# A change to a kernel

A Trainium2 kernel in Tile for eight cores. Each change is traced through the code before it is run; then its result is given, and at the end why.

## The inputs

From the reference program:

~~~python
kernel_name = 'mk_flamingo_gated_d2_seqx_r4_7fe27d'
~~~

The reference program's inputs, by name, type and shape, before any split over the cores:

~~~text
x: bfloat16 [32, 100, 256]
ctx_1024: bfloat16 [32, 361, 256]
g_xattn: bfloat16 [2]
g_ffn: bfloat16 [2]
L0_xattn_Q_weight: bfloat16 [256, 256]
L0_xattn_K_weight: bfloat16 [256, 256]
L0_xattn_V_weight: bfloat16 [256, 256]
L0_xattn_Q_A: bfloat16 [16, 256]
L0_xattn_Q_B: bfloat16 [256, 16]
L0_xattn_K_A: bfloat16 [16, 256]
L0_xattn_K_B: bfloat16 [256, 16]
L0_xattn_V_A: bfloat16 [16, 256]
L0_xattn_V_B: bfloat16 [256, 16]
L0_xattn_O_weight: bfloat16 [256, 256]
L0_ffn_gate_w: bfloat16 [8, 256]
L0_ffn_gate_b: bfloat16 [8]
L0_ffn_w1: bfloat16 [8, 1024, 256]
L0_ffn_b1: bfloat16 [8, 1024]
L0_ffn_w2: bfloat16 [8, 256, 1024]
L0_ffn_b2: bfloat16 [8, 256]
L1_ffn_w1: bfloat16 [1024, 256]
L1_ffn_b1: bfloat16 [1024]
L1_ffn_w2: bfloat16 [256, 1024]
L1_ffn_b2: bfloat16 [256]
L1_ffn_gamma: bfloat16 [256]
L1_ffn_beta: bfloat16 [256]
~~~

## The kernel

This version passes the check below. Parts that the changes do not touch are left out, as marked.

~~~python
from contextlib import ExitStack
from concourse import mybir
import concourse.bass as bass
ET = mybir.EngineType
ALU = mybir.AluOpType
AF = mybir.ActivationFunctionType
AX = mybir.AxisListType
BF = mybir.dt.bfloat16
F16 = mybir.dt.float16
F32 = mybir.dt.float32
I32 = mybir.dt.int32
U32 = mybir.dt.uint32
CORES = ("core_a", "core_b", "hbm")
GROUPS = [list(range(8))]
T = 100
NB = 4
NT = T * NB
D = 256
H = 1024
NE = 8
KS = [(0, 128), (128, 128), (256, 105)]
SK = 361
EPS = 1e-5
RND = 1536.0
def input_shard_spec():
    return {
        "x": (CORES, None, None),
        "ctx_1024": (CORES, None, None),
        "L0_ffn_w1": (CORES, None, None),
        "L0_ffn_w2": (CORES, None, None),
        "L1_ffn_w1": (CORES, None),
        "L1_ffn_w2": (None, CORES),
    }
def kernel(tc, ins, outs):
    nc = tc.nc
    V, S, G, PE = nc.vector, nc.scalar, nc.gpsimd, nc.tensor
    with tc.sbuf_pool(name="sb", bufs=1) as sb, tc.sbuf_pool(name="wk", bufs=4) as wk:
# ... lines 38 to 40 left out
        ea = early.enter_context(tc.sbuf_pool(name="ea", bufs=1))
# ... lines 42 to 44 left out
        def tpsum(dt):
            n = 512 if dt == F32 else 1024
            return pT.tile([128, n], dt, name="tp", tag="tp")
        def mpsum():
            return pM.tile([128, 512], F32, name="mm", tag="mm")
        def apsum():
            return pA.tile([128, 512], F32, name="ac", tag="ac")
        order = ExitStack()
        order.enter_context(tc.manual_schedule(engines={ET.PE, ET.Pool, ET.DVE, ET.Activation}))
        onesb = sb.tile([128, 128], BF, name="onesb")
        V.memset(onesb[:], 1.0)
        idb = sb.tile([128, 128], BF, name="idb")
        G.affine_select(out=idb[:], in_=onesb[:], compare_op=ALU.is_equal, fill=0.0, base=0, pattern=[[1, 128]], channel_multiplier=-1)
        negh = sb.tile([128, 4], F32, name="negh")
        V.memset(negh[:], -0.5)
        onesf = sb.tile([128, 128], F32, name="onesf")
        V.memset(onesf[:], 1.0)
        cs = sb.tile([128, 33], F32, name="cs")
        V.memset(cs[:, 0:1], -200.0)
        xs = sb.tile([128, 2, 2 * NT], BF, name="xs")
        V.memset(xs[:, :, NT:2 * NT], 0.0)
        yTs = [sb.tile([128, 2, NT], BF, name=f"yT{i}") for i in range(3)]
        b1r = sb.tile([128, H], BF, name="b1r")
        hmT = [sb.tile([128, T], BF, name=f"hmT{i}") for i in range(3)]
        V.memset(b1r[:], 0.0)
        for t_ in hmT:
            V.memset(t_[:], 0.0)
        ld = nc.sync.dma_start
        xb = sb.tile([T, NB, D], BF, name="xb")
        w1n = ea.tile([128, 8, D], BF, name="w1n")
        w2n = ea.tile([128, 2, H], BF, name="w2n")
        w1s = ea.tile([128, D], BF, name="w1s")
        w2s = ea.tile([128, 2, 128], BF, name="w2s")
        cb = sb.tile([128, NB, 3, D], BF, name="cb")
        gts = sb.tile([128, 4], BF, name="gts")
        gw = sb.tile([8, D], BF, name="gw")
        gb = sb.tile([128, 8], BF, name="gb")
        b1n = sb.tile([8, H], BF, name="b1n")
        b2n = sb.tile([8, D], BF, name="b2n")
        gaB = sb.tile([128, D], BF, name="gaB")
        beB = sb.tile([128, D], BF, name="beB")
        b2B = sb.tile([128, D], BF, name="b2B")
        wqkvo, lA, lB = {}, {}, {}
        def load_w(n):
            if n != "O":
                lB[n] = ea.tile([128, 2, 16], BF, name="lB" + n)
                ld(out=lB[n][:], in_=ins[f"L0_xattn_{n}_B"].rearrange("(k p) r -> p k r", p=128))
                lA[n] = ea.tile([16, D], BF, name="lA" + n)
                ld(out=lA[n][:], in_=ins[f"L0_xattn_{n}_A"][:, :])
            wqkvo[n] = ea.tile([128, 2, D], BF, name="w" + n)
            ld(out=wqkvo[n][:], in_=ins[f"L0_xattn_{n}_weight"].rearrange("(k p) e -> p k e", p=128))
        load_w("Q")
        load_w("K")
        ld(out=xb[:], in_=ins["x"].rearrange("b t d -> t b d"))
        ld(out=w1n[:], in_=ins["L0_ffn_w1"][0].rearrange("(a p) d -> p a d", p=128))
        ld(out=gts[:, 0:2], in_=ins["g_xattn"][:].partition_broadcast(128))
        ld(out=gts[:, 2:4], in_=ins["g_ffn"][:].partition_broadcast(128))
        ld(out=w1s[:], in_=ins["L1_ffn_w1"][:, :])
        ld(out=w2s[:], in_=ins["L1_ffn_w2"].rearrange("(k p) h -> p k h", p=128))
        ld(out=w2n[:], in_=ins["L0_ffn_w2"][0].rearrange("(a p) d -> p a d", p=128))
        load_w("V")
        load_w("O")
        ld(out=gw[:], in_=ins["L0_ffn_gate_w"][:, :])
        ld(out=gb[:], in_=ins["L0_ffn_gate_b"][:].partition_broadcast(128))
        for t_, n in ((b1n, "L0_ffn_b1"), (b2n, "L0_ffn_b2")):
            ld(out=t_[:], in_=ins[n][:, :])
        ld(out=b1r[0:2, :], in_=ins["L1_ffn_b1"][:].partition_broadcast(2))
        for t_, n in ((gaB, "L1_ffn_gamma"), (beB, "L1_ffn_beta"), (b2B, "L1_ffn_b2")):
            ld(out=t_[:], in_=ins[n][:].partition_broadcast(128))
        for b in range(2):
            G.dma_start(out=cb[:, b, 0:2], in_=ins["ctx_1024"][b, 0:256].rearrange("(k p) e -> p k e", p=128))
        G.dma_start(out=cb[0:105, :, 2], in_=ins["ctx_1024"][:, 256:361].rearrange("b p e -> p b e"))
        for b in range(2, NB):
            G.dma_start(out=cb[:, b, 0:2], in_=ins["ctx_1024"][b, 0:256].rearrange("(k p) e -> p k e", p=128))
        def warm(n, pool=None):
            ps = (pool or apsum)()
            for _ in range(n):
                PE.matmul(ps[:, 0:128], onesb[:], onesb[:], start=True, stop=True)
        warm(24)
        wsend = ea.tile([128, 4, 1024], BF, name="wsend")
        wall = [sb.tile([128, 8, 1024], BF, name=f"wall{i}") for i in range(4)]
        asend = sb.tile([128, 2], F32, name="asend")
        aall = sb.tile([128, 8, 2], F32, name="aall")
        lsend = ea.tile([128, 512], BF, name="lsend")
        lw = sb.tile([128, 8, 512], BF, name="lw")
        mine = sb.tile([T, NB, D], BF, name="mine")
        coll = ExitStack()
        cc = coll.enter_context(tc.collective(replica_groups=GROUPS, shared_outs=[w[:] for w in wall] + [aall[:], lw[:]], sems=6))
        def send(dst, src, i):
            return cc.remote_dma_broadcast_einops(dst, src, remote_sem=cc.sems[i], repeat="R p f -> S p R f")
        xT = ea.tile([128, 2, NT], BF, name="xT")
        st = sb.tile([T, NB, 6], F32, name="bnst")
        mv0 = sb.tile([T, NB, 2], F32, name="mv0")
        r0 = sb.tile([T, NB], F32, name="r0")
        incs = [None] * 4
        def x_t(k):
            ps = tpsum(BF)
            for b in range(NB):
                PE.transpose(ps[:, b * T:(b + 1) * T], xb[:, b, k * 128:(k + 1) * 128], idb[0:T, 0:T])
            S.copy(xT[:, k], ps[:, 0:NT])
        def w1_part(half, cp):
            ps = tpsum(BF)
            for k in range(2):
                for i in range(4):
                    PE.transpose(ps[:, (k * 4 + i) * 128:(k * 4 + i + 1) * 128], w1n[:, half * 4 + i, k * 128:(k + 1) * 128], idb[:])
            cp(wsend[:, half], ps[:])
        def w2_part(dt_, cp):
            ps = tpsum(BF)
            for ht in range(8):
                PE.transpose(ps[:, ht * 128:(ht + 1) * 128], w2n[:, dt_, ht * 128:(ht + 1) * 128], idb[:])
            cp(wsend[:, 2 + dt_], ps[:])
        def send_w(i):
            incs[i] = send(wall[i][:], wsend[:, i], i)
        wc, lBT, lm = {}, {}, {}
        def lora_t(n):
            ps = tpsum(BF)
            for k in range(2):
                PE.transpose(ps[0:16, k * 128:(k + 1) * 128], lB[n][:, k], idb[:])
            lBT[n] = wk.tile([16, D], BF, name="lBT")
            S.copy(lBT[n][:], ps[0:16, 0:256])
        def lora_m(n):
            lm[n] = mpsum()
            for k in range(2):
                PE.matmul(lm[n][:, k * 256:(k + 1) * 256], idb[:], wqkvo[n][:, k], start=True, stop=False)
                PE.matmul(lm[n][:, k * 256:(k + 1) * 256], lBT[n][:, k * 128:(k + 1) * 128], lA[n][:, :], start=False, stop=True)
            wc[n] = ea.tile([128, 2, D], BF, name="wc" + n)
        def lora_q():
            m = lm["Q"]
            rs = wk.tile([128, 2], F32, name="rs")
            V.tensor_reduce(rs[:], m[:].rearrange("p (k e) -> p k e", k=2), AX.X, ALU.add)
            V.tensor_scalar(rs[:], rs[:], -1.0 / D, None, ALU.mult)
            for k in range(2):
                V.tensor_scalar(wc["Q"][:, k], m[:, k * 256:(k + 1) * 256], rs[:, k:k + 1], None, ALU.add)
        def lora_kv(n):
            S.copy(wc[n][:].rearrange("p k e -> p (k e)"), lm[n][:])
        def prod(dst, l, r):
            m = mpsum()
            for e in range(2):
                for f in range(2):
                    PE.matmul(m[:, e * 256:(e + 1) * 256], l[:, f, e * 128:(e + 1) * 128], r[:, f], start=(f == 0), stop=(f == 1))
            S.copy(dst[:].rearrange("p k e -> p (k e)"), m[:])
        cT = [ea.tile([128, 2, SK], BF, name=f"cT{b}") for b in range(NB)]
        def ctx_t(b, cp):
            ps = tpsum(BF)
            for e in range(2):
                for kt, (k0, kn) in enumerate(KS):
                    PE.transpose(ps[:, e * 512 + k0:e * 512 + k0 + kn], cb[0:kn, b, kt, e * 128:(e + 1) * 128], idb[0:kn, 0:kn])
            cp(cT[b][:], ps[:].rearrange("p (e k) -> p e k", e=2)[:, :, 0:SK])
        Mw = ea.tile([128, 2, D], BF, name="Mw")
        qm = ea.tile([128, 2, NT], BF, name="qm")
        r16 = sb.tile([T, NB], F32, name="r16")
        r16n = sb.tile([T, NB], F32, name="r16n")
        tg = sb.tile([128, 4], F32, name="tg")
        ss = sb.tile([T, NB], F32, name="ss")
        at = [ea.tile([T, SK], BF, name=f"at{b}") for b in range(NB)]
        sm = {}
        def qm_k(k, cp):
            m = mpsum()
            for e in range(2):
                PE.matmul(m[:, 0:NT], Mw[:, e, k * 128:(k + 1) * 128], xT[:, e], start=(e == 0), stop=(e == 1))
            cp(qm[:, k], m[:, 0:NT])
        def score(b):
            m = mpsum()
            for e in range(2):
                PE.matmul(m[0:T, 0:SK], qm[:, e, b * T:(b + 1) * T], cT[b][:, e], start=(e == 0), stop=(e == 1))
            mx = wk.tile([T, 1], F32, name="mx")
            V.tensor_reduce(mx[:], m[0:T, 0:SK], AX.X, ALU.max)
            V.tensor_tensor(mx[:], mx[:], r16n[:, b:b + 1], ALU.mult)
            S.activation(at[b][:], m[0:T, 0:SK], AF.Exp, bias=mx[:], scale=r16[:, b:b + 1], accum_out=ss[:, b:b + 1])
        def norm(b):
            sc = wk.tile([T, 1], F32, name="sc")
            V.reciprocal(sc[:], ss[:, b:b + 1])
            V.tensor_scalar(at[b][:], at[b][:], sc[:], tg[0:T, 0:1], ALU.mult, ALU.mult)
        def split(src, shape, name):
            hl = ea.tile([shape[0], 2] + shape[1:], BF, name=name)
            V.tensor_copy(hl[:, 0], src)
            V.tensor_tensor(hl[:, 1], src, hl[:, 0], ALU.subtract)
            return hl
        def gproj(l, r, name):
            m = mpsum()
            for f in range(2):
                for i in range(2):
                    for d in range(2):
                        PE.matmul(m[:, f * 8:(f + 1) * 8], l[:, d, f * 128:(f + 1) * 128], r[:, i, d], start=(i == 0 and d == 0), stop=(i == 1 and d == 1))
            return split(m[:, 0:16].rearrange("p (f e) -> p f e", f=2), [128, 2, 8], name)
        lora_t("Q")
        lora_t("K")
        lora_m("Q")
# ... lines 233 to 237 left out
        for b in range(NB):
            V.bn_stats(st[:, b], xb[:, b])
        prod(Mw, wc["Q"], wc["K"])
        warm(8)
        ctx_t(0, V.tensor_copy)
        for b in range(NB):
            V.bn_aggr(mv0[:, b], st[:, b])
        V.tensor_scalar(r0[:], mv0[:, :, 1], EPS, None, ALU.add)
        G.tensor_tensor(r0[:], r0[:], negh[0:T, :], ALU.pow)
        w1_part(0, S.copy)
        V.tensor_reduce(asend[:, 0:1], w1s[:], AX.X, ALU.add, apply_absolute_value=True)
        V.tensor_reduce(asend[:, 1:2], w2s[:].rearrange("p a b -> p (a b)"), AX.X, ALU.add, apply_absolute_value=True)
        qm_k(0, S.copy)
        qm_k(1, V.tensor_copy)
        V.tensor_scalar(r16[:], r0[:], 1.0 / 16, None, ALU.mult)
        V.tensor_scalar(r16n[:], r0[:], -1.0 / 16, None, ALU.mult)
        S.activation(tg[:], gts[:], AF.Tanh)
        ctx_t(1, S.copy)
        score(0)
        ctx_t(2, V.tensor_copy)
        score(1)
        ctx_t(3, S.copy)
        score(2)
        norm(0)
        score(3)
        w1_part(1, V.tensor_copy)
        idh = sb.tile([128, 128], F16, name="idh")
        for b in range(1, NB):
            norm(b)
        V.tensor_copy(idh[:], idb[:])
        hold = sb.tile([1, 8], F32, name="hold")
        inc_a = send(aall[:], asend[:], 4)
        G.tensor_scalar(hold[:], gb[0:1, :], 1.0, None, ALU.mult)
        send_w(0)
        send_w(1)
        lora_t("V")
        ps = tpsum(BF)
        for k in range(2):
            for f in range(2):
                PE.transpose(ps[:, (k * 2 + f) * 128:(k * 2 + f + 1) * 128], wqkvo["O"][:, f, k * 128:(k + 1) * 128], idb[:])
        woT = ea.tile([128, 2, D], BF, name="woT")
        S.copy(woT[:].rearrange("p k e -> p (k e)"), ps[:, 0:512])
        lora_m("V")
        lora_kv("V")
        gwc = ea.tile([8, D], F32, name="gwc")
        gws = sb.tile([8, 1], F32, name="gws")
        V.tensor_reduce(gws[:], gw[:], AX.X, ALU.add)
        V.tensor_scalar(gws[:], gws[:], -1.0 / D, None, ALU.mult)
        V.tensor_scalar(gwc[:], gw[:], gws[:], None, ALU.add)
        gwh = split(gwc[:], [8, D], "gwh")
        gT = ea.tile([128, 2, 2, 8], BF, name="gT")
        Nw = ea.tile([128, 2, D], BF, name="Nw")
        prod(Nw, wc["V"], woT)
        ps = tpsum(BF)
        for i in range(2):
            for k in range(2):
                PE.transpose(ps[:, (i * 2 + k) * 8:(i * 2 + k + 1) * 8], gwh[:, i, k * 128:(k + 1) * 128], idb[0:8, 0:8])
        V.tensor_copy(gT[:].rearrange("p i k e -> p (i k e)"), ps[:, 0:32])
        w2_part(0, S.copy)
        uT = gproj(wqkvo["O"], gT, "uT")
        w2_part(1, S.copy)
        send_w(2)
        send_w(3)
        ng = gproj(wc["V"], uT, "ng")
        x1 = sb.tile([T, NB, D], BF, name="x1")
        xc = ea.tile([T, NB, D], BF, name="xc")
        s1 = sb.tile([T, NB], F32, name="s1")
        q1 = sb.tile([T, NB], F32, name="q1")
        nm1 = sb.tile([T, NB], F32, name="nm1")
        lgp = apsum()
        aT, ac = {}, {}
        def attn_a(b):
            ps = tpsum(BF)
            for kt, (k0, kn) in enumerate(KS):
                PE.transpose(ps[0:kn, kt * T:(kt + 1) * T], at[b][:, k0:k0 + kn], idb[0:T, 0:T])
            aT[b] = wk.tile([128, 3, T], BF, name="aT")
            V.tensor_copy(aT[b][:, 0:2].rearrange("p a b -> p (a b)"), ps[:, 0:2 * T])
            V.tensor_copy(aT[b][0:105, 2], ps[0:105, 2 * T:3 * T])
        def attn_b(b):
            m = mpsum()
            for e in range(2):
                for kt, (k0, kn) in enumerate(KS):
                    PE.matmul(m[:, e * T:(e + 1) * T], cb[0:kn, b, kt, e * 128:(e + 1) * 128], aT[b][0:kn, kt], start=(kt == 0), stop=(kt == 2))
            ac[b] = wk.tile([128, 2, T], BF, name="ac_")
            S.copy(ac[b][:].rearrange("p a b -> p (a b)"), m[:, 0:2 * T])
        def attn_c(b):
            m = mpsum()
            for e in range(2):
                PE.matmul(m[0:T, 0:D], ac[b][:, e], Nw[:, e], start=(e == 0), stop=(e == 1))
            n = 0
            for l, r in ((xT[:, :, b * T:(b + 1) * T], gT), (ac[b][:], ng)):
                for e in range(2):
                    PE.matmul(lgp[0:T, b * 16:(b + 1) * 16].rearrange("p (i e) -> p i e", i=2), l[:, e], r[:, :, e], start=(n == 0), stop=(n == 3))
                    n += 1
            V.scalar_tensor_tensor(out=x1[:, b], in0=m[0:T, 0:D], scalar=1.0, in1=xb[:, b], op0=ALU.mult, op1=ALU.add, accum_out=s1[:, b:b + 1])
            V.tensor_scalar(nm1[:, b:b + 1], s1[:, b:b + 1], -1.0 / D, None, ALU.mult)
        def attn_d(b):
            jk = wk.tile([T, D], BF, name="jk", bufs=2)
            S.activation(jk[:], x1[:, b], AF.Square, bias=nm1[:, b:b + 1], accum_out=q1[:, b:b + 1])
            S.activation(xc[:, b], x1[:, b], AF.Identity, bias=nm1[:, b:b + 1])
        mab = sb.tile([128, 2], F32, name="mab")
        sw = sb.tile([128, 2], F32, name="sw")
        qk = sb.tile([128, 2], F32, name="qk")
        asum = sb.tile([128, 2], F32, name="asum")
        qw = ea.tile([128, 2, D], BF, name="qw")
        l1 = {}
        def l1_a():
            cc.wait_inc(cc.sems[4], inc_a, acquire=[aall[:]])
            V.tensor_reduce(asum[:], aall[:].rearrange("p r c -> p c r"), AX.X, ALU.add)
            l1["m"] = mpsum()
            PE.matmul(l1["m"][:, 0:2], onesf[:], asum[:], start=True, stop=True)
        def l1_b():
            V.tensor_scalar(mab[:], l1["m"][:, 0:2], 1.0 / (H * D), EPS, ALU.mult, ALU.max)
            V.reciprocal(sw[:], mab[:])
            V.tensor_scalar(qw[:, 0], w1s[:], sw[:, 0:1], 192.0, ALU.mult, ALU.add)
            V.tensor_scalar(qw[:, 1], w2s[:].rearrange("p a b -> p (a b)"), sw[:, 1:2], 192.0, ALU.mult, ALU.add)
            V.tensor_scalar(qw[:], qw[:], 191.0, 193.0, ALU.max, ALU.min)
            V.tensor_scalar(qk[:], mab[:], tg[:, 3:4], None, ALU.mult)
        def l1_c():
            ps = tpsum(BF)
            for i in range(4):
                PE.transpose(ps[:, i * 128:(i + 1) * 128], qw[:, i // 2, (i % 2) * 128:(i % 2 + 1) * 128], idb[:])
            S.activation(lsend[:], ps[:, 0:512], AF.Copy, bias=-192.0)
        for i in range(NB + 2):
            if i < NB:
                attn_a(i)
            if 0 <= i - 1 < NB:
                attn_b(i - 1)
            if 0 <= i - 2 < NB:
                attn_c(i - 2)
                attn_d(i - 2)
            if i == 1:
                l1_a()
            if i == 2:
                l1_b()
                l1_c()
        inc_l = send(lw[:], lsend[:], 5)
        triu = sb.tile([128, 128], BF, name="triu")
        G.affine_select(out=triu[:], in_=onesb[:], compare_op=ALU.is_gt, fill=0.0, base=0, pattern=[[1, 128]], channel_multiplier=-1)
        iot8 = sb.tile([128, 8], F32, name="iot8")
        G.iota(iot8[:], [[1, 8]], base=0, channel_multiplier=0, allow_small_or_imprecise_dtypes=True)
        iotp = sb.tile([128, NT], BF, name="iotp")
        G.iota(iotp[:], [[1, NT]], base=-200, channel_multiplier=0, allow_small_or_imprecise_dtypes=True)
        r1 = sb.tile([T, NB], F32, name="r1")
        lg = sb.tile([T, NB, 8], F32, name="lg")
        lg4 = lgp[0:T, 0:64].rearrange("p (b i e) -> p b i e", b=NB, i=2)
        m8 = sb.tile([T, NB, 8], F32, name="m8")
        i8 = sb.tile([T, NB, 8], U32, name="i8")
        tg1 = sb.tile([128, 1], F32, name="tg1")
        Gm = sb.tile([128, NB, 2, D], BF, name="Gm")
        def gate_a(lo, hi):
            V.tensor_scalar(r1[:, lo:hi], q1[:, lo:hi], 1.0 / D, EPS, ALU.mult, ALU.add)
            G.tensor_tensor(r1[:, lo:hi], r1[:, lo:hi], negh[0:T, lo:hi], ALU.pow)
            V.tensor_copy(lg[:, lo:hi], lg4[:, lo:hi, 1])
            V.tensor_tensor(lg[:, lo:hi], lg[:, lo:hi], lg4[:, lo:hi, 0], ALU.add)
        def gate_b(lo, hi):
            V.tensor_tensor(lg[:, lo:hi], lg[:, lo:hi], r1[:, lo:hi].unsqueeze(2).to_broadcast([T, hi - lo, 8]), ALU.mult)
            V.tensor_tensor(lg[:, lo:hi], lg[:, lo:hi], gb[0:T].unsqueeze(1).to_broadcast([T, hi - lo, 8]), ALU.add)
            for b in range(lo, hi):
                V.max(out=m8[:, b], in_=lg[:, b])
            for b in range(lo, hi):
                V.max_index(out=i8[:, b], in_max=m8[:, b], in_values=lg[:, b])
        def gmat(b):
            m = mpsum()
            for d in range(2):
                for kt, (k0, kn) in enumerate(KS):
                    PE.matmul(m[:, d * 256:(d + 1) * 256], cb[0:kn, b, kt, d * 128:(d + 1) * 128], cb[0:kn, b, kt], start=(kt == 0), stop=(kt == 2))
            S.activation(Gm[:, b].rearrange("p a b -> p (a b)"), m[:], AF.Copy, scale=tg1[:])
        V.tensor_scalar(tg1[:], tg[:, 1:2], 1.0 / T, None, ALU.mult)
        gate_a(0, 3)
        gate_a(3, 4)
        gate_b(0, 3)
        for b in range(2):
            gmat(b)
        b1T = sb.tile([128, 10, 8], F32, name="b1T")
        ps = tpsum(BF)
# ... lines 414 to 419 left out
        warm(10)
        gate_b(3, 4)
        ex = sb.tile([T, NB, 8], F32, name="ex")
        i2 = sb.tile([T, NB, 2], F32, name="i2")
        es = sb.tile([T, NB], F32, name="es")
        w_ = sb.tile([T, NB], F32, name="w_")
        p1 = sb.tile([T, NB], F32, name="p1")
        oh = sb.tile([T, NE, NB], BF, name="oh")
        t1 = sb.tile([T, NE, NB], F32, name="t1")
        reg = sb.tile([1, 16], I32, name="reg")
        nn = sb.tile([1, 8], F32, name="nn")
        pos = sb.tile([T, NB], F32, name="pos")
        V.tensor_tensor(ex[:], m8[:], m8[:, :, 0:1].to_broadcast([T, NB, 8]), ALU.subtract)
        V.tensor_copy(i2[:], i8[:, :, 0:2])
        V.scalar_tensor_tensor(out=es[:], in0=ex[:, :, 1], scalar=-87.3, in1=i2[:, :, 1], op0=ALU.is_gt, op1=ALU.mult)
# ... lines 435 to 441 left out
        gd = sb.tile([1, 2], F32, name="gd")
# ... lines 443 to 456 left out
        V.tensor_tensor(p1[:], p1[:], r1[:], ALU.mult)
        V.tensor_scalar(reg[:, 8:16], c4, 200.0, None, ALU.add)
        V.tensor_tensor(w_[:], w_[:], p1[:], ALU.mult)
        Pw = ea.tile([T, NB, NT], BF, name="Pw")
        Pm = sb.tile([T, NB, NT], BF, name="Pm")
        for b in range(NB):
            V.tensor_scalar(Pw[:, b], iotp[0:T], pos[:, b:b + 1], w_[:, b:b + 1], ALU.is_equal, ALU.mult)
        _, nreg = nc.values_load_multi_w_load_instructions(reg[0:1, 0:8], engines=(ET.PE, ET.Activation, ET.DVE), min_val=1, max_val=NT, skip_runtime_bounds_check_because="token counts of one core, clamped to at least 1")
        _, oreg = nc.values_load_multi_w_load_instructions(reg[0:1, 8:16], engines=(ET.DVE, ET.Pool), min_val=0, max_val=NT, skip_runtime_bounds_check_because="a prefix sum of token counts of one core")
        shr = {}
        def shapes(e):
            for nm, eng in (("pe", PE), ("act", S), ("dve", V)):
                h = eng.shape_register(e)
                eng.move_shape([h], [[(1, nreg[e])]])
                shr[nm, e] = h
# ... lines 472 to 485 left out
        for t_ in yTs:
            G.memset(t_[:], 0.0)
        b2t = sb.tile([T, D], F32, name="b2t")
        PT = sb.tile([T, NB, NT], BF, name="PT")
        yc = sb.tile([128, 2, 2 * NT], BF, name="yc")
        xe, hT = {}, {}
        def dispatch(e):
            if not e:
                xe[e] = xs
                return
            xe[e] = wk.tile([128, 2, NT], BF, name="xe", tag="xe")
            V.tensor_copy(xe[e][:], xs[:, :, bass.ds(oreg[e], NT)])
        def mm1(e):
            hT[e] = wk.tile([128, 8, NT], BF, name="hT", tag="hT", bufs=2)
            for ht in range(8):
                half, i = divmod(ht, 4)
                m = pH.tile([128, 512], F32, name="mh", tag="mh")
                for k in range(2):
                    PE.matmul(m[:, 0:NT].shape_from_register(shr["pe", e]), wall[half][:, e, (k * 4 + i) * 128:(k * 4 + i + 1) * 128],
                              xe[e][:, k, 0:NT].shape_from_register(shr["pe", e]), start=(k == 0), stop=(k == 1))
                if ht in (1, 4, 6):
                    V.tensor_scalar(hT[e][:, ht].shape_from_register(shr["dve", e]), m[:, 0:NT].shape_from_register(shr["dve", e]), b1T[:, ht, e:e + 1], 0.0, ALU.add, ALU.max)
                else:
                    S.activation(hT[e][:, ht].shape_from_register(shr["act", e]), m[:, 0:NT].shape_from_register(shr["act", e]), AF.Relu, bias=b1T[:, ht, e:e + 1])
        def mm2(e):
            yT = yTs[e % 3]
            for dt_ in range(2):
                m = pY.tile([128, 512], F32, name="my", tag="my")
                for ht in range(8):
                    PE.matmul(m[:, 0:NT].shape_from_register(shr["pe", e]), wall[2 + dt_][:, e, ht * 128:(ht + 1) * 128],
                              hT[e][:, ht].shape_from_register(shr["pe", e]), start=(ht == 0), stop=(ht == 7))
                if dt_:
                    V.tensor_scalar(yT[:, dt_].shape_from_register(shr["dve", e]), m[:, 0:NT].shape_from_register(shr["dve", e]), b1T[:, 9, e:e + 1], None, ALU.add)
                else:
                    S.activation(yT[:, dt_].shape_from_register(shr["act", e]), m[:, 0:NT].shape_from_register(shr["act", e]), AF.Identity, bias=b1T[:, 8, e:e + 1])
                if e >= NE - 2:
                    V.tensor_copy(yc[:, dt_, bass.ds(oreg[e], NT)], yT[:, dt_])
            if e < NE - 2:
                G.tensor_copy(yc[:, :, bass.ds(oreg[e], NT)], yT[:])
        def wpsum():
            return pW.tile([128, 512], F32, name="wm", tag="wm")
        def perm(p):
            V.tensor_scalar(Pm[:, p], iotp[0:T], pos[:, p:p + 1], None, ALU.is_equal)
        def perm_t(p):
            ps = pY.tile([128, 1024], BF, name="my", tag="my")
            for b in range(NB):
                PE.transpose(ps[0:T, b * T:(b + 1) * T], Pm[:, b, p * T:(p + 1) * T], idb[0:T, 0:T])
            V.tensor_copy(PT[:, p], ps[0:T, 0:NT])
        dispatch(0)
        dispatch(1)
        for e in range(NE):
# ... lines 537 to 544 left out
            if e < 2:
                perm(2 * e)
                perm(2 * e + 1)
            elif e < 6:
                perm_t(e - 2)
        mm2(NE - 1)
        warm(12, wpsum)
        G.tensor_scalar(b2t[:], b2B[0:T], tg[0:T, 3:4], None, ALU.mult)
        cc.wait_inc(cc.sems[5], inc_l, acquire=[lw[:]])
        coll.close()
        ps2.close()
        early.close()
        la = late.enter_context(tc.sbuf_pool(name="la", bufs=1, reuse_waits="tile"))
        every = [la.tile([T, 8, D], BF, name=f"every{b}") for b in range(NB)]
# ... lines 559 to 563 left out
        ysb = la.tile([T, NB, D], BF, name="ysb")
# ... lines 565 to 570 left out
        x2 = la.tile([T, NB, D], BF, name="x2")
        x2c = la.tile([T, NB, D], BF, name="x2c")
        x3 = la.tile([T, NB, D], F32, name="x3")
        x3b = la.tile([T, NB, D], F32, name="x3b")
        stt = {n: sb.tile([T, NB], F32, name=n) for n in ("s2", "nm2", "q2_", "r2", "s3", "nm3", "q3", "r3")}
        def col(n, b):
            return stt[n][:, b:b + 1]
        def rstd(r, q, b):
            V.tensor_scalar(col(r, b), col(q, b), 1.0 / D, EPS, ALU.mult, ALU.add)
            G.tensor_tensor(col(r, b), col(r, b), negh[0:T, 0:1], ALU.pow)
        def chain(b):
            t = {}
            def x2_mm():
                t["m"] = mpsum()
                for p in range(NB):
                    PE.matmul(t["m"][0:T, 0:D], PT[:, p, b * T:(b + 1) * T], ysb[:, p], start=(p == 0), stop=(p == 3))
            def x2_res():
                V.scalar_tensor_tensor(out=x2[:, b], in0=t["m"][0:T, 0:D], scalar=tg[0:T, 2:3], in1=x1[:, b], op0=ALU.mult, op1=ALU.add, accum_out=col("s2", b))
                V.tensor_scalar(col("nm2", b), col("s2", b), -1.0 / D, None, ALU.mult)
                V.tensor_scalar(x2c[:, b], x2[:, b], col("nm2", b), None, ALU.add)
            def x2_tr():
                t["p"] = tpsum(BF)
                for k in range(2):
                    PE.transpose(t["p"][:, k * T:(k + 1) * T], x2c[:, b, k * 128:(k + 1) * 128], idb[0:T, 0:T])
            def x2_sq():
                jk = wk.tile([T, D], BF, name="jk", bufs=2)
                S.activation(jk[:], x2c[:, b], AF.Square, accum_out=col("q2_", b))
            def x2_cp():
                t["x2T"] = la.tile([128, 2, T], BF, name="x2T", bufs=3)
                S.copy(t["x2T"][:].rearrange("p k t -> p (k t)"), t["p"][:, 0:2 * T])
            def x2_rs():
                rstd("r2", "q2_", b)
            def x3_mm():
                t["m"] = mpsum()
                for k in range(2):
                    PE.matmul(t["m"][0:T, 0:D], t["x2T"][:, k], Gm[:, b, k], start=(k == 0), stop=(k == 1))
            def x3_res():
                V.scalar_tensor_tensor(out=x3[:, b], in0=t["m"][0:T, 0:D], scalar=col("r2", b), in1=x2[:, b], op0=ALU.mult, op1=ALU.add, accum_out=col("s3", b))
                V.tensor_scalar(col("nm3", b), col("s3", b), -1.0 / D, None, ALU.mult)
            def x3_sq():
                jk = wk.tile([T, D], BF, name="jk", bufs=2)
                S.activation(jk[:], x3[:, b], AF.Square, bias=col("nm3", b), accum_out=col("q3", b))
            def x3_c():
                t["h"] = la.tile([T, D], F32, name="h", bufs=3)
                S.activation(t["h"][:], x3[:, b], AF.Identity, bias=col("nm3", b))
            def x3_h():
                G.tensor_tensor(t["h"][:], t["h"][:], gaB[0:T], ALU.mult)
            def x3_rs():
                rstd("r3", "q3", b)
            def ln_q():
                h = t["h"]
                V.scalar_tensor_tensor(out=h[:], in0=h[:], scalar=col("r3", b), in1=beB[0:T], op0=ALU.mult, op1=ALU.add)
                am = t["am"] = wk.tile([T, 4], F32, name="am")
# ... lines 624 to 626 left out
                t["q"] = la.tile([T, D], F16, name="q", bufs=3)
                V.tensor_scalar(t["q"][:], h[:], am[:, 1:2], RND, ALU.mult, ALU.add)
                t["hm"] = wk.tile([T, 2], BF, name="hm")
# ... lines 630 to 632 left out
                G.tensor_tensor(am[:, 2:3], am[:, 0:1], mab[0:T, 0:1], ALU.mult)
            def q_tr():
                t["p"] = tpsum(F16)
                for k in range(2):
                    PE.transpose(t["p"][:, k * T:(k + 1) * T], t["q"][:, k * 128:(k + 1) * 128], idh[0:T, 0:T])
                t["p2"] = tpsum(BF)
                PE.transpose(t["p2"][0:2, 0:T], t["hm"][:], idb[0:T, 0:T])
            def q_cp():
                t["qT"] = la.tile([128, 2, T], BF, name="qT", bufs=3)
                V.tensor_scalar(t["qT"][:].rearrange("p a b -> p (a b)"), t["p"][:, 0:2 * T], RND, None, ALU.subtract)
            def hm_cp():
                S.copy(hmT[b % 3][0:2, :], t["p2"][0:2, 0:T])
            def up():
                t["m"] = []
                for hf in range(2):
                    m = pU.tile([128, 512], F32, name="up", tag="up")
                    for k in range(2):
                        PE.matmul(m[0:T, :], t["qT"][:, k], lw[:, hf * 4:(hf + 1) * 4, k * 128:(k + 1) * 128], start=(k == 0), stop=False)
                    PE.matmul(m[0:T, :], hmT[b % 3][:], b1r[:, hf * 512:(hf + 1) * 512], start=False, stop=True)
                    t["m"].append(m)
                t["g"] = la.tile([T, H], BF, name="g", bufs=3)
            def gelu(hf):
                def f():
                    S.activation(t["g"][:, hf * 512:(hf + 1) * 512], t["m"][hf][0:T, :], AF.Gelu, scale=t["am"][:, 2:3])
                return f
            parts = 2 if b == NB - 1 else 1
            w = H // parts
            def g_max(i):
                def f():
                    if not i:
                        t["bm"] = wk.tile([T, 4], F32, name="bm")
                    V.tensor_reduce(t["bm"][:, i:i + 1], t["g"][:, i * w:(i + 1) * w], AX.X, ALU.max, apply_absolute_value=True)
                return f
            def g_sc():
                bm = t["bm"]
                if parts == 2:
                    V.tensor_tensor(bm[:, 0:1], bm[:, 0:1], bm[:, 1:2], ALU.max)
                V.tensor_scalar(bm[:, 0:1], bm[:, 0:1], EPS, 1.0 / 127, ALU.max, ALU.mult)
                V.reciprocal(bm[:, 2:3], bm[:, 0:1])
                G.tensor_tensor(bm[:, 3:4], bm[:, 0:1], qk[0:T, 1:2], ALU.mult)
                t["q2"] = la.tile([T, H], F16, name="q2", bufs=3)
                t["g2T"] = la.tile([128, 8, T], BF, name="g2T", bufs=3)
                G.tensor_tensor(x3b[:, b], b2t[:], x3[:, b], ALU.add)
            def g_q(i):
                def f():
                    V.tensor_scalar(t["q2"][:, i * w:(i + 1) * w], t["g"][:, i * w:(i + 1) * w], t["bm"][:, 2:3], RND, ALU.mult, ALU.add)
                return f
            def hs(i):
                return range(i * 8 // parts, (i + 1) * 8 // parts)
            def g_tr(i):
                def f():
                    t["p", i] = tpsum(F16)
                    for j, h_ in enumerate(hs(i)):
                        PE.transpose(t["p", i][:, j * T:(j + 1) * T], t["q2"][:, h_ * 128:(h_ + 1) * 128], idh[0:T, 0:T])
                return f
            def g_cp(i):
                def f():
                    S.activation(t["g2T"][:, hs(i)[0]:hs(i)[-1] + 1].rearrange("p a b -> p (a b)"), t["p", i][:, 0:len(hs(i)) * T], AF.Copy, bias=-RND)
                return f
            def down(i):
                def f():
                    if not i:
                        t["m"] = mpsum()
                    for h_ in hs(i):
                        PE.matmul(t["m"][0:T, 0:D], t["g2T"][:, h_], lw[:, h_, 256:512], start=(h_ == 0), stop=(h_ == 7))
                return f
            def out():
                V.scalar_tensor_tensor(out=mine[:, b], in0=t["m"][0:T, 0:D], scalar=t["bm"][:, 3:4], in1=x3b[:, b], op0=ALU.mult, op1=ALU.add)
            def give():
                inc = send(every[b][:], mine[:, b], b)
                cc.wait_inc(cc.sems[b], inc, acquire=[every[b][:]])
                ld(out=outs[0].rearrange("(r b) t d -> b t r d", b=NB)[b], in_=every[b][:])
            c = [("PE", .45, x2_mm, "M", 1, 1), ("V", .8, x2_res), ("S", .4, x2_sq), ("PE", .15, x2_tr, "T", 1, 1), ("S", .25, x2_cp), ("V", .1, x2_rs),
                 ("PE", .25, x3_mm, "M", 1, 1), ("V", .55, x3_res), ("S", .4, x3_c), ("S", .5, x3_sq), ("G", .65, x3_h), ("V", .1, x3_rs), ("G", .65, lambda: None),
                 ("V", 1.6, ln_q), ("PE", .3, q_tr, "T", 2, 2), ("V", .2, q_cp), ("S", .2, hm_cp), ("PE", 1.3, up, "U", 2, 3 if parts == 2 else 2), ("S", .6, gelu(0))]
# ... lines 708 to 716 left out
        plan = []
        def place(steps, least):
            now, at_ = 0.0, []
            for i, (eng, dur, *_) in enumerate(steps):
                now = max(now, least.get(i, 0.0))
                for lo, hi in sorted(busy[eng]):
                    if now + dur <= lo:
                        break
                    now = max(now, hi)
                at_.append((now, now + dur))
                now += dur + 0.12
            return at_
# ... lines 729 to 749 left out
        for (_, lo), (hi, _) in zip(spans, spans[1:]):
            if hi - lo > 0.3:
                plan.append((lo, len(plan), lambda n=int((hi - lo) * 10): warm(n, wpsum)))
# ... lines 753 to 758 left out
~~~

## The check

Each version is built for the chip and then run in the instruction-level simulator with its race detector on. The run must end, and the outputs must be finite and agree with the reference within bounds. A version can fail by a data race, a semaphore race, a deadlock, NaN or inf, wrong values, a read of memory that it has not written, or a refusal by the build. The simulator fills memory that was never written with NaN and refuses most reads of bytes that still belong to an earlier tile. Tile gives a tile its slot at its first write; tiles of one tag take their slots in the order in which the code first writes them, while other ready work may be reordered; a deadlock over slots is found when the kernel is built.

## Change 1, to the kernel above

~~~diff
--- before.py
+++ after.py
@@ -94,8 +94,8 @@
             wqkvo[n] = ea.tile([128, 2, D], BF, name="w" + n)
             ld(out=wqkvo[n][:], in_=ins[f"L0_xattn_{n}_weight"].rearrange("(k p) e -> p k e", p=128))
         load_w("Q")
+        ld(out=xb[:], in_=ins["x"].rearrange("b t d -> t b d"))
         load_w("K")
-        ld(out=xb[:], in_=ins["x"].rearrange("b t d -> t b d"))
         ld(out=w1n[:], in_=ins["L0_ffn_w1"][0].rearrange("(a p) d -> p a d", p=128))
         ld(out=gts[:, 0:2], in_=ins["g_xattn"][:].partition_broadcast(128))
         ld(out=gts[:, 2:4], in_=ins["g_ffn"][:].partition_broadcast(128))
@@ -111,6 +111,7 @@
         ld(out=b1r[0:2, :], in_=ins["L1_ffn_b1"][:].partition_broadcast(2))
         for t_, n in ((gaB, "L1_ffn_gamma"), (beB, "L1_ffn_beta"), (b2B, "L1_ffn_b2")):
             ld(out=t_[:], in_=ins[n][:].partition_broadcast(128))
+        G.memset(yTs[0][:], 0.0)
         for b in range(2):
             G.dma_start(out=cb[:, b, 0:2], in_=ins["ctx_1024"][b, 0:256].rearrange("(k p) e -> p k e", p=128))
         G.dma_start(out=cb[0:105, :, 2], in_=ins["ctx_1024"][:, 256:361].rearrange("b p e -> p b e"))
@@ -162,26 +163,30 @@
                 PE.transpose(ps[0:16, k * 128:(k + 1) * 128], lB[n][:, k], idb[:])
             lBT[n] = wk.tile([16, D], BF, name="lBT")
             S.copy(lBT[n][:], ps[0:16, 0:256])
-        def lora_m(n):
+        def lora_m(n, add=True):
             lm[n] = mpsum()
             for k in range(2):
-                PE.matmul(lm[n][:, k * 256:(k + 1) * 256], idb[:], wqkvo[n][:, k], start=True, stop=False)
-                PE.matmul(lm[n][:, k * 256:(k + 1) * 256], lBT[n][:, k * 128:(k + 1) * 128], lA[n][:, :], start=False, stop=True)
+                if add:
+                    PE.matmul(lm[n][:, k * 256:(k + 1) * 256], idb[:], wqkvo[n][:, k], start=True, stop=False)
+                PE.matmul(lm[n][:, k * 256:(k + 1) * 256], lBT[n][:, k * 128:(k + 1) * 128], lA[n][:, :], start=not add, stop=True)
             wc[n] = ea.tile([128, 2, D], BF, name="wc" + n)
+        rsB = ea.tile([128, 2, 128], BF, name="rsB")
         def lora_q():
             m = lm["Q"]
             rs = wk.tile([128, 2], F32, name="rs")
-            V.tensor_reduce(rs[:], m[:].rearrange("p (k e) -> p k e", k=2), AX.X, ALU.add)
-            V.tensor_scalar(rs[:], rs[:], -1.0 / D, None, ALU.mult)
             for k in range(2):
-                V.tensor_scalar(wc["Q"][:, k], m[:, k * 256:(k + 1) * 256], rs[:, k:k + 1], None, ALU.add)
+                V.scalar_tensor_tensor(out=wc["Q"][:, k], in0=m[:, k * 256:(k + 1) * 256], scalar=1.0, in1=wqkvo["Q"][:, k], op0=ALU.mult, op1=ALU.add, accum_out=rs[:, k:k + 1])
+            for k in range(2):
+                V.tensor_scalar(rsB[:, k], onesb[:], rs[:, k:k + 1], -1.0 / D, ALU.mult, ALU.mult)
         def lora_kv(n):
             S.copy(wc[n][:].rearrange("p k e -> p (k e)"), lm[n][:])
-        def prod(dst, l, r):
+        def prod(dst, l, r, extra=None):
             m = mpsum()
             for e in range(2):
                 for f in range(2):
-                    PE.matmul(m[:, e * 256:(e + 1) * 256], l[:, f, e * 128:(e + 1) * 128], r[:, f], start=(f == 0), stop=(f == 1))
+                    PE.matmul(m[:, e * 256:(e + 1) * 256], l[:, f, e * 128:(e + 1) * 128], r[:, f], start=(f == 0), stop=(f == 1 and extra is None))
+                for f in range(2 if extra is not None else 0):
+                    PE.matmul(m[:, e * 256:(e + 1) * 256], extra[:, f], r[:, f], start=False, stop=(f == 1))
             S.copy(dst[:].rearrange("p k e -> p (k e)"), m[:])
         cT = [ea.tile([128, 2, SK], BF, name=f"cT{b}") for b in range(NB)]
         def ctx_t(b, cp):
@@ -228,83 +233,54 @@
                         PE.matmul(m[:, f * 8:(f + 1) * 8], l[:, d, f * 128:(f + 1) * 128], r[:, i, d], start=(i == 0 and d == 0), stop=(i == 1 and d == 1))
             return split(m[:, 0:16].rearrange("p (f e) -> p f e", f=2), [128, 2, 8], name)
         lora_t("Q")
+        lora_m("Q", add=False)
         lora_t("K")
-        lora_m("Q")
         lora_m("K")
         lora_q()
         lora_kv("K")
         x_t(0)
         x_t(1)
+        warm(6)
         for b in range(NB):
             V.bn_stats(st[:, b], xb[:, b])
-        prod(Mw, wc["Q"], wc["K"])
-        warm(8)
-        ctx_t(0, V.tensor_copy)
+        prod(Mw, wc["Q"], wc["K"], rsB)
         for b in range(NB):
             V.bn_aggr(mv0[:, b], st[:, b])
-        V.tensor_scalar(r0[:], mv0[:, :, 1], EPS, None, ALU.add)
-        G.tensor_tensor(r0[:], r0[:], negh[0:T, :], ALU.pow)
-        w1_part(0, S.copy)
-        V.tensor_reduce(asend[:, 0:1], w1s[:], AX.X, ALU.add, apply_absolute_value=True)
-        V.tensor_reduce(asend[:, 1:2], w2s[:].rearrange("p a b -> p (a b)"), AX.X, ALU.add, apply_absolute_value=True)
+        G.tensor_scalar(r16[:], mv0[:, :, 1], float(D), D * EPS, ALU.mult, ALU.add)
+        G.tensor_tensor(r16[:], r16[:], negh[0:T, :], ALU.pow)
+        ctx_t(0, V.tensor_copy)
+        ctx_t(1, V.tensor_copy)
+        S.activation(tg[:], gts[:], AF.Tanh)
         qm_k(0, S.copy)
         qm_k(1, V.tensor_copy)
-        V.tensor_scalar(r16[:], r0[:], 1.0 / 16, None, ALU.mult)
-        V.tensor_scalar(r16n[:], r0[:], -1.0 / 16, None, ALU.mult)
-        S.activation(tg[:], gts[:], AF.Tanh)
-        ctx_t(1, S.copy)
+        V.tensor_scalar(r16n[:], r16[:], -1.0, None, ALU.mult)
+        ctx_t(2, S.copy)
         score(0)
-        ctx_t(2, V.tensor_copy)
+        w1_part(0, V.tensor_copy)
         score(1)
         ctx_t(3, S.copy)
+        V.tensor_reduce(asend[:, 0:1], w1s[:], AX.X, ALU.add, apply_absolute_value=True)
         score(2)
         norm(0)
         score(3)
-        w1_part(1, V.tensor_copy)
-        idh = sb.tile([128, 128], F16, name="idh")
-        for b in range(1, NB):
-            norm(b)
-        V.tensor_copy(idh[:], idb[:])
-        hold = sb.tile([1, 8], F32, name="hold")
-        inc_a = send(aall[:], asend[:], 4)
-        G.tensor_scalar(hold[:], gb[0:1, :], 1.0, None, ALU.mult)
-        send_w(0)
-        send_w(1)
-        lora_t("V")
-        ps = tpsum(BF)
-        for k in range(2):
-            for f in range(2):
-                PE.transpose(ps[:, (k * 2 + f) * 128:(k * 2 + f + 1) * 128], wqkvo["O"][:, f, k * 128:(k + 1) * 128], idb[:])
-        woT = ea.tile([128, 2, D], BF, name="woT")
-        S.copy(woT[:].rearrange("p k e -> p (k e)"), ps[:, 0:512])
-        lora_m("V")
-        lora_kv("V")
+        norm(1)
+        V.tensor_reduce(asend[:, 1:2], w2s[:].rearrange("p a b -> p (a b)"), AX.X, ALU.add, apply_absolute_value=True)
         gwc = ea.tile([8, D], F32, name="gwc")
         gws = sb.tile([8, 1], F32, name="gws")
         V.tensor_reduce(gws[:], gw[:], AX.X, ALU.add)
+        norm(2)
         V.tensor_scalar(gws[:], gws[:], -1.0 / D, None, ALU.mult)
-        V.tensor_scalar(gwc[:], gw[:], gws[:], None, ALU.add)
-        gwh = split(gwc[:], [8, D], "gwh")
-        gT = ea.tile([128, 2, 2, 8], BF, name="gT")
-        Nw = ea.tile([128, 2, D], BF, name="Nw")
-        prod(Nw, wc["V"], woT)
-        ps = tpsum(BF)
-        for i in range(2):
-            for k in range(2):
-                PE.transpose(ps[:, (i * 2 + k) * 8:(i * 2 + k + 1) * 8], gwh[:, i, k * 128:(k + 1) * 128], idb[0:8, 0:8])
-        V.tensor_copy(gT[:].rearrange("p i k e -> p (i k e)"), ps[:, 0:32])
-        w2_part(0, S.copy)
-        uT = gproj(wqkvo["O"], gT, "uT")
-        w2_part(1, S.copy)
-        send_w(2)
-        send_w(3)
-        ng = gproj(wc["V"], uT, "ng")
+        norm(3)
+        V.tensor_scalar(gwc[:], gw[:], gws[:], 16.0, ALU.add, ALU.mult)
+        hold = sb.tile([1, 8], F32, name="hold")
+        G.tensor_scalar(hold[:], gb[0:1, :], 1.0, None, ALU.mult)
+        send_w(0)
+        inc_a = send(aall[:], asend[:], 4)
         x1 = sb.tile([T, NB, D], BF, name="x1")
         xc = ea.tile([T, NB, D], BF, name="xc")
         s1 = sb.tile([T, NB], F32, name="s1")
         q1 = sb.tile([T, NB], F32, name="q1")
         nm1 = sb.tile([T, NB], F32, name="nm1")
-        lgp = apsum()
         aT, ac = {}, {}
         def attn_a(b):
             ps = tpsum(BF)
@@ -320,6 +296,38 @@
                     PE.matmul(m[:, e * T:(e + 1) * T], cb[0:kn, b, kt, e * 128:(e + 1) * 128], aT[b][0:kn, kt], start=(kt == 0), stop=(kt == 2))
             ac[b] = wk.tile([128, 2, T], BF, name="ac_")
             S.copy(ac[b][:].rearrange("p a b -> p (a b)"), m[:, 0:2 * T])
+        lora_t("V")
+        ps = tpsum(BF)
+        for k in range(2):
+            for f in range(2):
+                PE.transpose(ps[:, (k * 2 + f) * 128:(k * 2 + f + 1) * 128], wqkvo["O"][:, f, k * 128:(k + 1) * 128], idb[:])
+        woT = ea.tile([128, 2, D], BF, name="woT")
+        S.copy(woT[:].rearrange("p k e -> p (k e)"), ps[:, 0:512])
+        w1_part(1, S.copy)
+        send_w(1)
+        lora_m("V")
+        lora_kv("V")
+        attn_a(0)
+        gwh = split(gwc[:], [8, D], "gwh")
+        gT = ea.tile([128, 2, 2, 8], BF, name="gT")
+        attn_a(1)
+        attn_b(0)
+        Nw = ea.tile([128, 2, D], BF, name="Nw")
+        prod(Nw, wc["V"], woT)
+        ps = tpsum(BF)
+        for i in range(2):
+            for k in range(2):
+                PE.transpose(ps[:, (i * 2 + k) * 8:(i * 2 + k + 1) * 8], gwh[:, i, k * 128:(k + 1) * 128], idb[0:8, 0:8])
+        V.tensor_copy(gT[:].rearrange("p i k e -> p (i k e)"), ps[:, 0:32])
+        w2_part(0, V.tensor_copy)
+        uT = gproj(wqkvo["O"], gT, "uT")
+        attn_b(1)
+        attn_a(2)
+        w2_part(1, S.copy)
+        send_w(2)
+        send_w(3)
+        ng = gproj(wc["V"], uT, "ng")
+        lgp = apsum()
         def attn_c(b):
             m = mpsum()
             for e in range(2):
@@ -358,20 +366,19 @@
             for i in range(4):
                 PE.transpose(ps[:, i * 128:(i + 1) * 128], qw[:, i // 2, (i % 2) * 128:(i % 2 + 1) * 128], idb[:])
             S.activation(lsend[:], ps[:, 0:512], AF.Copy, bias=-192.0)
-        for i in range(NB + 2):
-            if i < NB:
-                attn_a(i)
-            if 0 <= i - 1 < NB:
-                attn_b(i - 1)
-            if 0 <= i - 2 < NB:
-                attn_c(i - 2)
-                attn_d(i - 2)
-            if i == 1:
-                l1_a()
-            if i == 2:
-                l1_b()
-                l1_c()
-        inc_l = send(lw[:], lsend[:], 5)
+        attn_b(2)
+        attn_c(0)
+        attn_a(3)
+        attn_d(0)
+        attn_c(1)
+        attn_b(3)
+        attn_d(1)
+        attn_c(2)
+        attn_d(2)
+        attn_c(3)
+        attn_d(3)
+        idh = sb.tile([128, 128], F16, name="idh")
+        G.tensor_copy(idh[:], idb[:])
         triu = sb.tile([128, 128], BF, name="triu")
         G.affine_select(out=triu[:], in_=onesb[:], compare_op=ALU.is_gt, fill=0.0, base=0, pattern=[[1, 128]], channel_multiplier=-1)
         iot8 = sb.tile([128, 8], F32, name="iot8")
@@ -386,7 +393,7 @@
         tg1 = sb.tile([128, 1], F32, name="tg1")
         Gm = sb.tile([128, NB, 2, D], BF, name="Gm")
         def gate_a(lo, hi):
-            V.tensor_scalar(r1[:, lo:hi], q1[:, lo:hi], 1.0 / D, EPS, ALU.mult, ALU.add)
+            G.tensor_scalar(r1[:, lo:hi], q1[:, lo:hi], D * EPS, None, ALU.add)
             G.tensor_tensor(r1[:, lo:hi], r1[:, lo:hi], negh[0:T, lo:hi], ALU.pow)
             V.tensor_copy(lg[:, lo:hi], lg4[:, lo:hi, 1])
             V.tensor_tensor(lg[:, lo:hi], lg[:, lo:hi], lg4[:, lo:hi, 0], ALU.add)
@@ -403,10 +410,12 @@
                 for kt, (k0, kn) in enumerate(KS):
                     PE.matmul(m[:, d * 256:(d + 1) * 256], cb[0:kn, b, kt, d * 128:(d + 1) * 128], cb[0:kn, b, kt], start=(kt == 0), stop=(kt == 2))
             S.activation(Gm[:, b].rearrange("p a b -> p (a b)"), m[:], AF.Copy, scale=tg1[:])
-        V.tensor_scalar(tg1[:], tg[:, 1:2], 1.0 / T, None, ALU.mult)
+        V.tensor_scalar(tg1[:], tg[:, 1:2], 16.0 / T, None, ALU.mult)
         gate_a(0, 3)
+        l1_a()
         gate_a(3, 4)
         gate_b(0, 3)
+        l1_b()
         for b in range(2):
             gmat(b)
         b1T = sb.tile([128, 10, 8], F32, name="b1T")
@@ -417,7 +426,9 @@
         S.copy(b1T[:].rearrange("p k e -> p (k e)"), ps[:, 0:80])
         for b in range(2, NB):
             gmat(b)
-        warm(10)
+        l1_c()
+        inc_l = send(lw[:], lsend[:], 5)
+        warm(6)
         gate_b(3, 4)
         ex = sb.tile([T, NB, 8], F32, name="ex")
         i2 = sb.tile([T, NB, 2], F32, name="i2")
@@ -454,13 +465,15 @@
         V.tensor_scalar(reg[:, 0:8], nn[:], 1.0, None, ALU.max)
         V.tensor_tensor(w_[:], w_[:], ex[:, :, 1], ALU.max)
         V.tensor_reduce(pos[:], t1[:].rearrange("p e b -> p b e"), AX.X, ALU.add)
-        V.tensor_tensor(p1[:], p1[:], r1[:], ALU.mult)
+        V.scalar_tensor_tensor(out=p1[:], in0=p1[:], scalar=16.0, in1=r1[:], op0=ALU.mult, op1=ALU.mult)
         V.tensor_scalar(reg[:, 8:16], c4, 200.0, None, ALU.add)
         V.tensor_tensor(w_[:], w_[:], p1[:], ALU.mult)
         Pw = ea.tile([T, NB, NT], BF, name="Pw")
         Pm = sb.tile([T, NB, NT], BF, name="Pm")
         for b in range(NB):
             V.tensor_scalar(Pw[:, b], iotp[0:T], pos[:, b:b + 1], w_[:, b:b + 1], ALU.is_equal, ALU.mult)
+        for b in range(NB):
+            V.tensor_scalar(Pm[:, b], iotp[0:T], pos[:, b:b + 1], None, ALU.is_equal)
         _, nreg = nc.values_load_multi_w_load_instructions(reg[0:1, 0:8], engines=(ET.PE, ET.Activation, ET.DVE), min_val=1, max_val=NT, skip_runtime_bounds_check_because="token counts of one core, clamped to at least 1")
         _, oreg = nc.values_load_multi_w_load_instructions(reg[0:1, 8:16], engines=(ET.DVE, ET.Pool), min_val=0, max_val=NT, skip_runtime_bounds_check_because="a prefix sum of token counts of one core")
         shr = {}
@@ -483,7 +496,7 @@
         pH = ps2.enter_context(tc.psum_pool(name="pH", bufs=5))
         pY = ps2.enter_context(tc.psum_pool(name="pY", bufs=2))
         pW = ps2.enter_context(tc.psum_pool(name="pW", bufs=1))
-        for t_ in yTs:
+        for t_ in yTs[1:]:
             G.memset(t_[:], 0.0)
         b2t = sb.tile([T, D], F32, name="b2t")
         PT = sb.tile([T, NB, NT], BF, name="PT")
@@ -524,8 +537,6 @@
                 G.tensor_copy(yc[:, :, bass.ds(oreg[e], NT)], yT[:])
         def wpsum():
             return pW.tile([128, 512], F32, name="wm", tag="wm")
-        def perm(p):
-            V.tensor_scalar(Pm[:, p], iotp[0:T], pos[:, p:p + 1], None, ALU.is_equal)
         def perm_t(p):
             ps = pY.tile([128, 1024], BF, name="my", tag="my")
             for b in range(NB):
@@ -542,13 +553,11 @@
                 shapes(e + 2)
             if e:
                 mm2(e - 1)
-            if e < 2:
-                perm(2 * e)
-                perm(2 * e + 1)
-            elif e < 6:
-                perm_t(e - 2)
+            if e >= NE - NB:
+                perm_t(e - NE + NB)
         mm2(NE - 1)
         warm(12, wpsum)
+        G.tensor_scalar(gaB[:], gaB[:], 16.0, None, ALU.mult)
         G.tensor_scalar(b2t[:], b2B[0:T], tg[0:T, 3:4], None, ALU.mult)
         cc.wait_inc(cc.sems[5], inc_l, acquire=[lw[:]])
         coll.close()
@@ -576,7 +585,7 @@
         def col(n, b):
             return stt[n][:, b:b + 1]
         def rstd(r, q, b):
-            V.tensor_scalar(col(r, b), col(q, b), 1.0 / D, EPS, ALU.mult, ALU.add)
+            G.tensor_scalar(col(r, b), col(q, b), D * EPS, None, ALU.add)
             G.tensor_tensor(col(r, b), col(r, b), negh[0:T, 0:1], ALU.pow)
         def chain(b):
             t = {}
@@ -702,9 +711,9 @@
                 inc = send(every[b][:], mine[:, b], b)
                 cc.wait_inc(cc.sems[b], inc, acquire=[every[b][:]])
                 ld(out=outs[0].rearrange("(r b) t d -> b t r d", b=NB)[b], in_=every[b][:])
-            c = [("PE", .45, x2_mm, "M", 1, 1), ("V", .8, x2_res), ("S", .4, x2_sq), ("PE", .15, x2_tr, "T", 1, 1), ("S", .25, x2_cp), ("V", .1, x2_rs),
-                 ("PE", .25, x3_mm, "M", 1, 1), ("V", .55, x3_res), ("S", .4, x3_c), ("S", .5, x3_sq), ("G", .65, x3_h), ("V", .1, x3_rs), ("G", .65, lambda: None),
-                 ("V", 1.6, ln_q), ("PE", .3, q_tr, "T", 2, 2), ("V", .2, q_cp), ("S", .2, hm_cp), ("PE", 1.3, up, "U", 2, 3 if parts == 2 else 2), ("S", .6, gelu(0))]
+            c = [("PE", .55, x2_mm, "M", 1, 1), ("V", .95, x2_res), ("S", .45, x2_sq), ("PE", .15, x2_tr, "T", 1, 1), ("S", .25, x2_cp), ("G", .75, x2_rs),
+                 ("PE", .3, x3_mm, "M", 1, 1), ("V", .6, x3_res), ("S", .4, x3_c), ("S", .5, x3_sq), ("G", .65, x3_h), ("G", .75, x3_rs),
+                 ("V", 1.75, ln_q), ("PE", .5, q_tr, "T", 2, 2), ("V", .25, q_cp), ("S", .25, hm_cp), ("PE", 1.4, up, "U", 2, 3 if parts == 2 else 2), ("S", .6, gelu(0))]
             if parts == 2:
                 c += [("V", .6, g_max(0)), ("S", .6, gelu(1)), ("V", .6, g_max(1)), ("V", .45, g_sc), ("V", .25, g_q(0)), ("PE", .25, g_tr(0), "T", 1, 2), ("V", .25, g_q(1)),
                       ("S", .45, g_cp(0)), ("PE", .25, g_tr(1), "T", 1, 1), ("S", .45, g_cp(1)), ("PE", .45, down(0), "M", 1, 2), ("PE", .45, down(1))]
@@ -749,7 +758,7 @@
         spans = sorted(busy["PE"])
         for (_, lo), (hi, _) in zip(spans, spans[1:]):
             if hi - lo > 0.3:
-                plan.append((lo, len(plan), lambda n=int((hi - lo) * 10): warm(n, wpsum)))
+                plan.append((lo, len(plan), lambda n=int((hi - lo) * 6): warm(n, wpsum)))
         for _, _, step in sorted(plan, key=lambda p: p[:2]):
             step()
         coll.close()
~~~

### Trace

1. Inventory in diff order.
- Loads: `xb` moves between Q and K; `G.memset(yTs[0][:], 0.0)` moves up before the Pool DMAs.
- `lora_m(n, add=True)` can skip the identity matmul; new `rsB` [128,2,128] bf16 in `ea`; `lora_q` fuses the add and the row sum; `prod` gains `extra`.
- Front section: `r0` dropped, `r16` built on Pool, contexts, `w1_part` and the `asend` sums reordered, `gwc` scaled by 16, `hold`, `send_w(0)` and the `asend` send swapped.
- Attention: V/O preparation interleaved with `attn_a`/`attn_b`; `lgp` created later; `idh` now on Pool.
- `gate_a` uses `D * EPS`; `l1_a/b/c` and `inc_l` move in among the gates; `tg1` and `p1` gain 16.
- `Pm` filled before the experts; `perm_t` runs at e = 4..7; `gaB` times 16; `rstd` on Pool; plan table loses a dummy step; warm counts change.

2. Does the Q product still equal the centred one? `wc["Q"][o,k,i]` becomes m + W, uncentred, with `accum_out=rs[:, k:k + 1]` the sum over 256 inputs. `rsB[:, k] = onesb * rs * (-1/D)`, so each of its 128 columns holds minus the row mean. `prod` adds `extra[:, f].T @ r[:, f]` for f = 0, 1, that is minus the sum over o of mean[o]·WK[o,:], to every output row. That is what centring produced. The mean is rounded to bf16, a relative error near 2^-9 of a small correction.

3. Accumulation flags. `lora_m("Q", add=False)`: one matmul per k, K = 16, `start=not add` = True, `stop=True`. For `prod` with `extra`, e = 0 issues start; plain; plain; stop, then e = 1 does the same on columns 256..511. The Trainium skill's PSUM page states that a first matmul clears bits over the whole bank. The e = 0 group has finished by then, and only the `has_written` bits, not data, are cleared, so its sums survive. For calls without `extra`, `range(0)` is empty and `stop=(f == 1 and extra is None)` is as before.

4. Operands of the fused op: `in0` is PSUM fp32, `in1` is SBUF bf16 `wqkvo["Q"]`, output bf16 SBUF, accumulator fp32. One PSUM tensor input only, both on 128 partitions. `rs` columns 0 and 1 are both written before the `rsB` ops read them, with Tile ordering same-engine reads. `rsB` is declared before `lora_q` is called. It costs 512 bytes per partition; growth is small.

5. Is the factor 16 carried everywhere? `r16 = (256·var + 256·EPS)^-0.5` = rstd/16, the old `r0/16`; `r16n = -r16`. No printed line reads `r0` any more.
- `r1 = (q1 + D·EPS)^-0.5` = rstd/16. It meets `gwc`·16 through `gwh`, `gT`, `uT`, `ng`, so both matmuls into `lgp` are 16 times larger, and `lg*r1` is right before `gb` is added.
- `p1 = p1·16·r1` restores the dispatch weight.
- `r2` is rstd/16; `tg1 = 16/T·tanh` makes `Gm` 16 times, and `x3_res` multiplies both.
- `r3` is rstd/16; `gaB`·16 in bf16 is exact, and `x3_h` uses `gaB` before `ln_q` multiplies by `r3`; `beB` is added unscaled.
The factors balance on every printed use.

6. Pool legality: `G.tensor_scalar` reads `mv0[:, :, 1]`, `q1`, `q2_`, `q3`, `gaB`, all SBUF. `G.tensor_copy(idh, idb)` is SBUF to SBUF. The skill's bar on Pool touching PSUM is not met by any of them.

7. First writes against reads.
- `tg` is written before `norm(0)`, with `gts` loaded by DMA.
- `asend[:, 0:1]` and `asend[:, 1:2]` both precede `send(aall...)`.
- `wsend[:,0]` is filled by `w1_part(0)` before `send_w(0)`; `wsend[:,1]` by `w1_part(1)` before `send_w(1)`; halves 2 and 3 by `w2_part` before theirs.
- `gwc` precedes `split`; `at[b]` is normalised for all four b before `attn_a(0)`; `cb` is already loaded.
- `attn_c(0)` needs `xT`, `gT`, `ng`, `Nw`, `ac[0]`, all emitted earlier.
- `idh` is written well before `q_tr`.

8. Attention order by hand: a0, a1, b0, b1, a2, then b2, c0, a3, d0, c1, b3, d1, c2, d2, c3, d3. Each a precedes its b, each b its c, each c its d. `aT` and `ac_` have four `wk` slots for four tiles, so none is reused. `s1`, `nm1` and `q1` columns are complete before `gate_a(0, 3)` and `gate_a(3, 4)`.

9. Could PSUM slots lock? Every `tp` tile is copied out by the next printed copy, and each `mm` tile by a following S or V op. The longest held new one is `l1["m"]`, written in `l1_a` and read in `l1_b`; between them `gate_a(3, 4)` and `gate_b(0, 3)` take no PSUM tile. `lgp` stays live across no warm until `warm(6)`, after `gate_a` has read it. The early `warm(6)` finishes before `lgp` is first written. No later tile is needed to free an earlier one.

10. Semaphores: sems 0 to 3 for `wall`, 4 for `aall`, 5 for `lw`; `send_w(0)` before `inc_a` only swaps streams on separate semaphores. `l1_a` waits after all four `send_w` and `asend` calls on each core, none of which depends on `aall`, so no core holds back a peer. `inc_l` follows `l1_c`, and `cc.wait_inc(cc.sems[5], inc_l...)` still precedes `coll.close()` and `early.close()`, so `lsend` outlives its send.

11. Permutations: `Pm[:, b]` is filled for b = 0..3 after `pos` and before the loop. `e >= NE - NB` gives e = 4..7 and arguments 0..3, so all of `PT` is written before `x2_mm`. Each `my` tile of `perm_t` is copied by V at once. `yTs[0]` is zeroed early, `yTs[1:]` later, before `mm2` writes them.

12. Does dropping the dummy Pool step shift the plan? The holds `"M", 1, 1`, `"T", 2, 2` and `"U", 2, ...` count steps after their own entry: x2_mm to x2_res, x2_tr to x2_cp, x3_mm to x3_res, q_tr over q_cp and hm_cp. None spans the removed entry. `x2_rs` still precedes `x3_res`, and `x3_rs` precedes `ln_q`, since starts rise within a chain. A gap above 0.3 gives n ≥ 1. The lines that pass `least` are left out, as is part of `ln_q`; no guess is made.

13. Weighing: no printed line fails. The riskiest new access is the `extra` accumulation with `rsB`, closed by `rsB` being written for both k and by `start=False, stop=(f == 1)` continuing one open group. What remains is the left-out planner and gate lines. The forecast is a pass.

Verdict before the run: it passes the check (chance of passing: 85 in 100).

### Result

The version passed the check.

## Why change 1 passed

A near version read memory that it had not written, or went out of bounds:

~~~text
concourse.bass_interp.WorkerFailure: Worker process crashed during simulation: 2 (exit code 1), 8 (exit code 1)
Worker 2 raised RuntimeError: Attempt to read data for sbuf tensor wsend_217 (id: 43) accessed memory that's uninitialized
(The other workers' errors are in this exception's `raised`, and on stderr.)
~~~

From that version to this one:

~~~diff
--- before.py
+++ after.py
@@ -277,5 +277,4 @@
         send_w(0)
         inc_a = send(aall[:], asend[:], 4)
-        send_w(1)
         x1 = sb.tile([T, NB, D], BF, name="x1")
         xc = ea.tile([T, NB, D], BF, name="xc")
@@ -306,4 +305,5 @@
         S.copy(woT[:].rearrange("p k e -> p (k e)"), ps[:, 0:512])
         w1_part(1, S.copy)
+        send_w(1)
         lora_m("V")
         lora_kv("V")
~~~

The rearranged sends could most easily have broken at `wsend`. It is one tile of four slices, and `send_w(i)` reads `wsend[:, i]`. Slice 1 has a single writer, `w1_part(1, ...)`, whose `cp(wsend[:, half], ps[:])` fills it. The change moves that call from before all the sends to after the `woT` copy. The printed version keeps it right by placing `send_w(1)` directly after `w1_part(1, S.copy)`. Slice 0 is filled before `send_w(0)`, and slices 2 and 3 by both `w2_part` calls before `send_w(2)` and `send_w(3)`.

The near version left `send_w(1)` behind `inc_a = send(aall[:], asend[:], 4)`, ahead of that writer. Tile builds dependencies from accesses already traced, so a send written before its producer has no edge to it. The message says worker 2 read uninitialized memory of `wsend_217`. It does not name the slice, but the two versions differ only in the place of `send_w(1)`, which reads slice 1, and the version with that call after `w1_part(1, S.copy)` passes; so slice 1 is the one. The worker 8 error is not printed.

The deciding rule is that a send must follow, in code order, the write of its source. It comes from Tile's dependency tracking and from the check's rule on never-written memory. What a chip would send in the near version is not run.

The trace in hindsight. The forecast was right. Step 7 decided it: "`wsend[:,1]` by `w1_part(1)` before `send_w(1)`" is the pairing that the near version lacked, and it holds in the printed order. Step 13 ranked the `extra` accumulation as riskiest; the near run shows that the send order was a real break point.

One reason in step 10 is false, though its conclusion stands: `cc.wait_inc(cc.sems[5], inc_l...)` executes nothing by itself and makes this core's later accesses of `lw` wait for the count, so its place before `early.close()` is not what keeps `lsend`. Tile's release of `lsend` depends on all accessors of the tile, the send among them. Step 9 rested on PSUM pool sizes that are left out, and step 12 on an assumed meaning of the plan fields, whose handling is left out. The pass shows that neither point broke this version and that the factor 16 of step 5 holds within the check's bounds; it does not confirm the assumed meaning of the plan fields.

To carry over. When a change moves the calls that fill slices of a shared send buffer, pair every send with the writer of its own slice and check that the writer comes first in the code, since Tile gives a send no edge to a write traced after it.
